# A change to a kernel

A Trainium2 kernel in Tile. Each change is traced through the code before it is run; then its result is given, and at the end why.

## The inputs

From the reference program:

~~~python
kernel_name = 'mk_early_fusion_d2_tok_img256_23ad08'
~~~

The reference program's inputs, by name, type and shape:

~~~text
x: float32 [16, 1, 336, 336]
txt: float32 [16, 128, 256]
L0_tok_conv_w: float32 [4, 1, 2, 2]
L0_tok_conv_b: float32 [4]
L0_tok_wq: float32 [256, 256]
L0_tok_bq: float32 [256]
L0_tok_wk: float32 [256, 256]
L0_tok_bk: float32 [256]
L0_tok_wv: float32 [256, 256]
L0_tok_bv: float32 [256]
L0_tok_wo: float32 [256, 256]
L0_tok_bo: float32 [256]
L0_attn_w_qkv: float32 [768, 256]
L0_attn_b_qkv: float32 [768]
L0_attn_rel_pos: float32 [8, 127]
L0_attn_w_out: float32 [256, 256]
L0_attn_b_out: float32 [256]
L0_ffn_gate_w: float32 [256, 8]
L0_ffn_gate_b: float32 [8]
L0_ffn_W1: float32 [8, 256, 512]
L0_ffn_b1: float32 [8, 512]
L0_ffn_W2: float32 [8, 512, 256]
L0_ffn_b2: float32 [8, 256]
L1_attn_Wk1: float32 [256, 256]
L1_attn_bk1: float32 [256]
L1_attn_Wk2: float32 [256, 64]
L1_attn_bk2: float32 [64]
L1_attn_Wq1: float32 [256, 256]
L1_attn_bq1: float32 [256]
L1_attn_Wq2: float32 [256, 64]
L1_attn_bq2: float32 [64]
L1_attn_Wv: float32 [256, 256]
L1_attn_bv: float32 [256]
L1_attn_ln_w: float32 [256]
L1_attn_ln_b: float32 [256]
L1_attn_Wo: float32 [256, 256]
L1_attn_bo: float32 [256]
L1_ffn_W_ih: float32 [1024, 256]
L1_ffn_W_hh: float32 [1024, 256]
L1_ffn_b_ih: float32 [1024]
L1_ffn_b_hh: float32 [1024]
L1_ffn_W_lin: float32 [2, 256]
L1_ffn_b_lin: float32 [2]
L1_ffn_fw_att: float32 [1, 256]
L1_ffn_bw_att: float32 [1, 256]
~~~

## The kernel

This version passes the check below. Parts that the changes do not touch are left out, as marked.

~~~python
from contextlib import ExitStack
import numpy as np
import concourse.bass as bass
import concourse.tile as tile
from concourse import mybir
from concourse.masks import make_identity
from concourse._compat import with_exitstack
F32 = mybir.dt.float32
AF = mybir.ActivationFunctionType
ALU = mybir.AluOpType
AX = mybir.AxisListType
PSUM = bass.MemoryType.PSUM
D = 256
T = 569
NIMG = 441
NH = 8
E = 8
HID = 512
EPS = 1e-5
PI_BELOW = 3.1415925
ROUND = 12582912.0
NC = 9
COLS = NC * 128
_COL_WIDTHS = [
    ("conv_w", 16), ("conv_b", 4), ("bq", 2), ("bk", 2), ("qb", 2), ("kb", 2),
    ("bk1", 2), ("bq1", 2), ("bk2", 1), ("bq2", 1), ("ln_w", 2), ("ln_b", 2),
    ("freq", 1), ("off", 1), ("isq", NC), ("early", 2),
]
COL = {}
_n = 0
for _name, _w in _COL_WIDTHS:
# ... lines 32 to 39 stand in the diff
REGION = [8 * 128 * len(g) + TILE for g in GROUPS]
TILES = [(2 * 8 * 128 * len(g) + E * (TILE - 1)) // TILE for g in GROUPS]
WPACK = 2 * HID + 4 + 4 * D + D
ROW = {n: i * D for i, n in enumerate(["bv", "bo", "vb", "b_out"])}
NROW = 4 * D
FLOW = {n: i * D for i, n in enumerate(["l1_bv", "l1_bo", "fw", "bw"])}
FLOW["b_lin"] = 4 * D
FLOW["gate_b"] = FLOW["b_lin"] + 2
FLOW["tile_no"] = FLOW["gate_b"] + E
FLOW["region"] = FLOW["tile_no"] + max(TILES)
NFLOW = FLOW["region"] + len(GROUPS) * E
def time_of_rows():
# ... lines 52 to 59 stand in the diff
        tok[at : at + 64] = np.concatenate([544 + np.arange(25), np.full(7, -1), np.arange(32)])
    return seq, tok
UNITS = np.arange(D).reshape(4, 2, 32).transpose(1, 0, 2).reshape(-1)
@with_exitstack
def kernel_body(ctx: ExitStack, tc: tile.TileContext, a: dict, out: bass.AP):
    nc = tc.nc
    NB = out.shape[0]
    NP = NB // 2
    const = ctx.enter_context(tc.tile_pool(name="const", bufs=1))
    ident = const.tile([128, 128], F32, name="ident")
    make_identity(nc, ident)
# ... lines 71 to 73 left out
    nc.scalar.dma_start(flow, a["flow"].to_broadcast([128, NFLOW]))
    mhalf = const.tile([128, NC], F32, name="mhalf")
    nc.vector.memset(mhalf, -0.5)
    def col(name, i=0, lo=0, hi=128):
        return cols[lo:hi, COL[name] + i : COL[name] + i + 1]
    def row(name, n=D, lo=0, hi=128):
        return rows[lo:hi, ROW[name] : ROW[name] + n]
    def frow(name, n=D, at=0):
        return flow[:, FLOW[name] + at : FLOW[name] + at + n]
    first_part = ExitStack()
    hp = first_part.enter_context(tc.tile_pool(name="hp", bufs=1))
    rows = hp.tile([128, NROW], F32, name="rows")
    nc.scalar.dma_start(rows, a["rows"].to_broadcast([128, NROW]))
    H = [hp.tile([128, NC, D], F32, name=f"h{p}") for p in range(NP)]
    for p in range(NP):
        nc.gpsimd.memset(H[p][:, 8, :], 0.0)
# ... lines 90 to 93 left out
    def row_stats(pool, src, n, name, tag="", bufs=2):
        mv = pool.tile([128, n, 2], F32, name=name + "_mv", tag="mv" + tag, bufs=bufs)
        for c in range(n):
            st = pool.tile([128, 6], F32, name=f"{name}_st{c}", tag="st", bufs=4)
            nc.vector.bn_stats(st, src[:, c, :])
            nc.vector.bn_aggr(mv[:, c, :], st)
        rstd = pool.tile([128, n], F32, name=name + "_rstd", tag="rstd" + tag, bufs=bufs)
        nc.gpsimd.tensor_scalar(rstd, mv[:, :, 1], EPS, None, ALU.add)
        nc.gpsimd.tensor_tensor(rstd, rstd, mhalf[:, :n], ALU.pow)
        return mv, rstd
    def norm_rows(pool, src, c, mv, rstd, name, bufs=3, to=None):
        xn = pool.tile([128, D], F32, name=name, tag="xn", bufs=bufs) if to is None else to
        nc.vector.tensor_scalar(
            xn, src[:, c, :], mv[:, c, 0:1], rstd[:, c : c + 1], ALU.subtract, ALU.mult
        )
        return xn
    def normed_columns(pool, psum, p, name, xT_bufs=1, also=None, keep=None):
        xT = pool.tile([128, 2, COLS], F32, name=name + "_xT", tag="xT", bufs=xT_bufs)
        mv, rstd = row_stats(pool, H[p], NC, name)
        for c0 in range(0, NC, 2):
            n = min(2, NC - c0)
            tr = psum.tile([128, 2, 2, 128], F32, name=f"{name}_tr{c0}", tag="tr")
            for j in range(n):
                xn = norm_rows(
                    pool, H[p], c0 + j, mv, rstd, f"{name}_xn{c0 + j}",
# ... lines 119 to 122 left out
                for k in range(2):
                    nc.tensor.transpose(tr[:, j, k, :], xn[:, k * 128 : (k + 1) * 128], ident)
            nc.scalar.copy(
# ... lines 126 to 129 left out
    with ExitStack() as st:
        wp = st.enter_context(tc.tile_pool(name="tok_w", bufs=1))
        wk = st.enter_context(tc.tile_pool(name="tok", bufs=1))
        ps = st.enter_context(tc.tile_pool(name="tok_ps", bufs=2, space=PSUM))
# ... lines 134 to 138 left out
        taps = load_taps(0)
        wq = load_kxn(wp, "tok_wq", 2, D)
        wkk = load_kxn(wp, "tok_wk", 2, D)
        wv = load_kxn(wp, "tok_wv", 2, D)
        wo = load_kxn(wp, "tok_wo", 2, D)
# ... lines 144 to 150 stand in the diff
            nonlocal n_evac
            n_evac += 1
            if n_evac % 2:
                nc.scalar.copy(o, i)
            else:
                nc.vector.tensor_copy(o, i)
        def features(p, s, F):
# ... lines 158 to 160 left out
            for c in range(4):
# ... lines 162 to 170 left out
                pt = ps.tile([128, 4, 128], F32, name=f"ft{b}_{c}", tag="ft", bufs=2)
                for i, (m, k, t0) in enumerate(whole):
                    nc.tensor.transpose(
                        pt[:, i, :112], F[:, s, c, m * 64 : m * 64 + 128], ident[:112, :112]
                    )
                    evac(fT[:, k, t0 : t0 + 110], pt[:, i, :110])
                for i, (m, k, half, t0, n, at) in enumerate(halves):
                    if c % 2 == 0:
                        src = pt[0:64, 0, at : at + n]
                    else:
                        nc.tensor.transpose(
                            pt[0:64, 2 + i, :112], F[:, s, c, m * 64 : m * 64 + 64], ident[:112, :112]
                        )
                        src = pt[0:64, 2 + i, at : at + n]
                    evac(fT[half : half + 64, k, t0 : t0 + n], src)
            return fT
        for p in range(NP):
            F = wk.tile([112, 2, 4, D], F32, name=f"F{p}", tag="F", bufs=1)
            for c in range(4):
                nc.vector.tensor_scalar(
                    F[:, :, c, :], taps[:, :, 0, :], col("conv_w", 4 * c, 0, 112),
                    col("conv_b", c, 0, 112), ALU.mult, ALU.add,
                )
                for i in range(1, 4):
                    nc.vector.scalar_tensor_tensor(
                        F[:, :, c, :], taps[:, :, i, :], col("conv_w", 4 * c + i, 0, 112),
                        F[:, :, c, :], ALU.mult, ALU.add,
# ... lines 198 to 203 stand in the diff
                QT = wk.tile([128, 2, 512], F32, name=f"tQT{b}", tag="QT", bufs=1)
                KT = wk.tile([128, 2, 512], F32, name=f"tKT{b}", tag="KT", bufs=1)
                V = wk.tile([128, 4, D], F32, name=f"tV{b}", tag="V", bufs=1)
                for ec in range(2):
                    for w, dst, bias in ((wq, QT, "bq"), (wkk, KT, "bk")):
                        mm = ps.tile([128, 512], F32, name=f"{bias}mm{b}_{ec}", tag="mm", bufs=3)
                        for k in range(2):
                            nc.tensor.matmul(
                                mm, w[:, k, ec * 128 : (ec + 1) * 128], fT[:, k, :],
                                start=(k == 0), stop=(k == 1),
                            )
                        if dst is QT:
                            nc.vector.tensor_scalar(
                                QT[:, ec, :], mm, col("bq", ec), 1.0 / 16.0, ALU.add, ALU.mult
                            )
                        else:
                            nc.scalar.activation(KT[:, ec, :], mm, AF.Identity, bias=col("bk", ec))
                for c in range(4):
                    mm = ps.tile([128, 512], F32, name=f"vmm{b}_{c}", tag="mm", bufs=3)
                    for k in range(2):
                        nc.tensor.matmul(
                            mm[:, :D], fT[:, k, c * 128 : (c + 1) * 128], wv[:, k, :],
                            start=(k == 0), stop=(k == 1),
                        )
                    nc.vector.tensor_tensor(V[:, c, :], mm[:, :D], row("bv"), ALU.add)
                PT = wk.tile([128, 4, 512], F32, name=f"tPT{b}", tag="PT", bufs=1)
                for c in range(4):
                    sc = ps.tile([128, 512], F32, name=f"tsc{b}_{c}", tag="sc", bufs=2)
                    for ec in range(2):
                        nc.tensor.matmul(
                            sc[:, :NIMG], QT[:, ec, c * 128 : (c + 1) * 128], KT[:, ec, :NIMG],
                            start=(ec == 0), stop=(ec == 1),
                        )
                    nmax = wk.tile([128, 1], F32, name=f"nmax{b}_{c}", tag="nmax", bufs=4)
                    nc.vector.tensor_reduce(nmax, sc[:, :NIMG], AX.X, ALU.max, negate=True)
# ... lines 239 to 241 left out
                    nc.scalar.activation(
                        P[:, :NIMG], sc[:, :NIMG], AF.Exp, bias=nmax, accum_out=ssum
                    )
                    rs = wk.tile([128, 1], F32, name=f"rs{b}_{c}", tag="rs", bufs=4)
                    nc.vector.reciprocal(rs, ssum)
                    nc.vector.tensor_scalar(P[:, :NIMG], P[:, :NIMG], rs, None, ALU.mult)
                    pt = ps.tile([128, 4, 128], F32, name=f"tpt{b}_{c}", tag="pt", bufs=1)
# ... lines 249 to 255 stand in the diff
                        nc.tensor.matmul(
# ... lines 257 to 274 stand in the diff
    HD = [dram.tile([128, NC, D], F32, name=f"HD{p}") for p in range(NP)]
    XS = [dram.tile([E * r + TILE, D], F32, name=f"XS{g}") for g, r in enumerate(REGION)]
    YS = [dram.tile([n * TILE, D], F32, name=f"YS{g}") for g, n in enumerate(TILES)]
    route = tc.alloc_tile_pool(name="route", bufs=1, side="right")
    picked = route.tile([128, NP, 2, NC, E], F32, name="picked")
    share = route.tile([128, NP, 2, NC], F32, name="share")
    slot = route.tile([128, NP, 2, NC], F32, name="slot")
    place0 = route.tile([128, NG, E], F32, name="place0")
    nc.vector.tensor_copy(place0.rearrange("p g e -> p (g e)"), frow("region", NG * E))
    before = route.tile([128, E, E], F32, name="before")
# ... lines 285 to 297 left out
    for g in range(NG):
# ... lines 299 to 301 left out
    def send_rows(p, wk, ps):
        XN = wk.tile([128, NC, D], F32, name=f"XN{p}", tag="XN", bufs=2)
        xT = normed_columns(wk, _Tagged(ps, 2), p, f"b{p}", keep=XN)
        gp = ps.tile([128, NC, E], F32, name=f"gp{p}", tag="rt", bufs=1)
# ... lines 306 to 312 left out
        nc.vector.tensor_tensor(
            pr, gp, frow("gate_b", E).unsqueeze(1).to_broadcast([128, NC, E]), ALU.add
        )
        red = wk.tile([128, NC], F32, name=f"red{p}", tag="red", bufs=1)
        over = red.unsqueeze(2).to_broadcast([128, NC, E])
# ... lines 318 to 324 left out
        own = pr.unsqueeze(3).to_broadcast([128, NC, E, E])
# ... lines 326 to 336 left out
        both = wk.tile([128, NC, E], F32, name=f"both{p}", tag="both", bufs=1)
# ... lines 338 to 341 left out
        for g, cs in enumerate(GROUPS):
# ... lines 343 to 349 left out
        for g, cs in enumerate(GROUPS):
# ... lines 351 to 354 left out
        for of, to in ((pr, share), (place, slot)):
# ... lines 356 to 359 left out
        at = wk.tile([128, 2, NC], mybir.dt.int32, name=f"at{p}", tag="at", bufs=2)
# ... lines 361 to 367 left out
    with ExitStack() as st:
        wp = st.enter_context(tc.tile_pool(name="win_w", bufs=1))
        wk = st.enter_context(tc.tile_pool(name="win", bufs=2))
        ps = st.enter_context(tc.tile_pool(name="win_ps", bufs=1, space=PSUM))
# ... lines 372 to 387 left out
        for p in range(NP):
            xT = normed_columns(wk, _Tagged(ps, 2), p, f"a{p}")
            for third in range(3):
                kb = KB[n_third % 2]
                n_third += 1
                cs = slice(third * 384, third * 384 + 384)
                QT = wk.tile([128, 2, 384], F32, name=f"QT{p}_{third}", tag="QT")
                for ec in range(2):
                    mm = ps.tile([128, 384], F32, name=f"q{p}_{third}_{ec}", tag="mm", bufs=2)
# ... lines 397 to 402 left out
                    mm = ps.tile([128, 384], F32, name=f"k{p}_{third}_{ec}", tag="mm", bufs=2)
# ... lines 404 to 414 left out
                V = wk.tile([128, 3, D], F32, name=f"V{p}_{third}", tag="V")
                for j in range(3):
                    c = 3 * third + j
                    mm = ps.tile([128, 384], F32, name=f"v{p}_{c}", tag="mm", bufs=2)
# ... lines 419 to 424 left out
                for j in range(3):
                    c = 3 * third + j
                    pb = PB[c % 2]
                    sc = ps.tile([128, NH, 64], F32, name=f"sc{p}_{c}", tag="sc", bufs=1)
                    for ec in range(2):
                        for w in range(2):
                            nc.tensor.matmul(
                                sc[64 * w : 64 * w + 64, 4 * ec : 4 * ec + 4, :],
                                QT[:, ec, j * 128 + 64 * w : j * 128 + 64 * w + 64],
                                kb[:, ec, 2 * j + w, :, :],
                                start=True, stop=True,
                            )
                    S = wk.tile([128, NH, 64], F32, name=f"S{p}_{c}", tag="S")
                    nc.vector.scalar_tensor_tensor(
                        S, sc, 32 ** -0.5, relm if c == 8 else rel, ALU.mult, ALU.add
                    )
                    mx = wk.tile([128, NH], F32, name=f"mx{p}_{c}", tag="mx", bufs=3)
                    nc.vector.tensor_reduce(mx, S, AX.X, ALU.max)
                    nc.gpsimd.tensor_tensor(
                        S, S, mx.unsqueeze(2).to_broadcast([128, NH, 64]), ALU.subtract
                    )
                    nc.scalar.activation(S, S, AF.Exp)
                    sm = wk.tile([128, NH], F32, name=f"sm{p}_{c}", tag="sm", bufs=3)
                    nc.vector.tensor_reduce(sm, S, AX.X, ALU.add)
                    rs = wk.tile([128, NH], F32, name=f"rs{p}_{c}", tag="rs", bufs=3)
                    nc.vector.reciprocal(rs, sm)
                    for w in range(2):
                        q = slice(64 * w, 64 * w + 64)
                        (nc.vector if w == 0 else nc.gpsimd).tensor_tensor(
                            pb[q, :, q], S[q], rs[q].unsqueeze(2).to_broadcast([64, NH, 64]), ALU.mult
                        )
                    PT = wk.tile([128, NH, 128], F32, name=f"PT{p}_{c}", tag="PT")
                    for g in range(2):
                        tr = ps.tile([128, 4, 128], F32, name=f"ptr{p}_{c}_{g}", tag="tr", bufs=2)
                        for i in range(4):
                            nc.tensor.transpose(tr[:, i, :], pb[:, 4 * g + i, :], ident)
                        nc.scalar.copy(PT[:, 4 * g : 4 * g + 4, :], tr)
                    av = ps.tile([128, 2, 128], F32, name=f"av{p}_{c}", tag="av", bufs=1)
                    for h in range(NH):
                        r = h % 4
                        nc.tensor.matmul(
                            av[32 * r : 32 * r + 32, h // 4, :], V[:, j, 32 * h : 32 * h + 32],
                            PT[:, h, :], start=True, stop=True,
                        )
                    AT = wk.tile([128, 2, 128], F32, name=f"AT{p}_{c}", tag="AT")
                    nc.vector.tensor_copy(AT, av)
                    ob = ps.tile([128, D], F32, name=f"ob{p}_{c}", tag="ob", bufs=1)
                    for ec in range(2):
                        nc.tensor.matmul(
                            ob, AT[:, ec, :], wout[:, ec, :], start=(ec == 0), stop=(ec == 1)
                        )
                    o = wk.tile([128, D], F32, name=f"o{p}_{c}", tag="o")
# ... lines 477 to 490 stand in the diff
    wl = load_kxn(ls, "W_lin", 2, 2, nc.scalar)
    sums = ls.tile([128, 3, 128], F32, name="sums")
    nc.scalar.dma_start(sums, a["sums"].rearrange("p (i n) -> p i n", i=3))
    rowA = ls.tile([128, D], F32, name="rowA")
    rowB = ls.tile([128, D], F32, name="rowB")
    nc.gpsimd.tensor_tensor(rowA, frow("fw"), frow("bw"), ALU.subtract)
    nc.gpsimd.tensor_scalar(rowA, rowA, 0.5, None, ALU.mult)
    nc.gpsimd.tensor_scalar(rowB, frow("bw"), 0.5, None, ALU.mult)
# ... lines 499 to 507 left out
    for k in range(2):
        for gate in (0, 1, 3):
            v = gate_columns(Whh[:, k, :], gate)
            nc.gpsimd.tensor_scalar(v, v, 0.5, None, ALU.mult)
    bg = ExitStack()
    l1w = bg.enter_context(tc.tile_pool(name="l1w", bufs=1))
    mo = bg.enter_context(tc.tile_pool(name="moe", bufs=2))
    wk = bg.enter_context(tc.tile_pool(name="pha", bufs=1))
    Wih = load_kxn(l1w, "W_ih", 2, 4 * D)
    LB = l1w.tile([128, 4 * D], F32, name="LB")
    with tc.tile_pool(name="lb", bufs=1) as lbp:
        b2 = lbp.tile([128, 4 * D], F32, name="LB2")
        nc.scalar.dma_start(LB, a["lstm_b"][0].to_broadcast([128, 4 * D]))
        nc.scalar.dma_start(b2, a["lstm_b"][1].to_broadcast([128, 4 * D]))
        nc.gpsimd.tensor_tensor(LB, LB, b2, ALU.add)
    for v in (Wih[:, 0, :], Wih[:, 1, :], LB):
        v = gate_columns(v, 2)
        nc.gpsimd.tensor_scalar(v, v, 2.0, None, ALU.mult)
    l1 = {}
    for n in ("Wk1", "Wq1", "Wv", "Wo"):
        l1[n] = load_kxn(l1w, n, 2, D)
    for n in ("Wk2", "Wq2"):
        t = l1w.tile([128, 2, 2, 64], F32, name=n)
        for i in range(2):
            nc.sync.dma_start(t[:, :, i, :], a[n].rearrange("(k p) n -> p k n", p=128))
# ... lines 533 to 539 stand in the diff
    def experts(g):
        NT, most = TILES[g], E * REGION[g]
        count = mo.tile([128, E], F32, name=f"count{g}", tag="count", bufs=1)
        nc.vector.tensor_tensor(
            count, place0[:, g, :], frow("region", E, g * E), ALU.subtract
        )
        need = mo.tile([128, E], F32, name=f"need{g}", tag="need", bufs=1)
        nc.vector.tensor_scalar(need, count, 1.0 / TILE, 0.5 - 0.5 / TILE, ALU.mult, ALU.add)
# ... lines 548 to 556 left out
        nc.vector.tensor_tensor(
            past, frow("tile_no", NT).unsqueeze(2).to_broadcast([128, NT, E]),
            end[:, 1:].unsqueeze(1).to_broadcast([128, NT, E]), ALU.is_ge,
# ... lines 560 to 562 left out
        nc.vector.tensor_tensor(
            past, past, need.unsqueeze(1).to_broadcast([128, NT, E]), ALU.mult
# ... lines 565 to 568 left out
        nc.vector.tensor_scalar(first, first, float(TILE), None, ALU.mult)
        nc.vector.scalar_tensor_tensor(
            first, expert, float(REGION[g]), first, ALU.mult, ALU.add
# ... lines 572 to 577 left out
        nc.vector.scalar_tensor_tensor(
            shift, end[:, :E], float(TILE), frow("region", E, g * E), ALU.mult, ALU.subtract
        )
        for c in GROUPS[g]:
            part = mo.tile([128, NP, 2, E], F32, name=f"ypart{c}", tag="ypart", bufs=1)
# ... lines 583 to 594 left out
        for e in range(E):
            at = planned(2 * NT + e, most - TILE)
            fill(g, nc.sync.dma_start(
                XS[g][bass.ds(at, TILE), :].rearrange("(i p) d -> p i d", p=128), zeros
            ))
        for j in range(NT):
            at = planned(j, most)
            e = planned(NT + j, E - 1)
            xs = mo.tile([128, 2, D], F32, name=f"xs{g}_{j}", tag="xs")
            nc.sync.dma_start(xs, XS[g][bass.ds(at, TILE), :].rearrange("(i p) d -> p i d", p=128))
            w = mo.tile([128, WPACK], F32, name=f"w{g}_{j}", tag="w")
            nc.sync.dma_start(w, a["wpack"][bass.ds(e, 1)].rearrange("e p n -> (e p) n"))
# ... lines 607 to 610 left out
            tr = bank(f"xtr{g}_{j}", "mo", 2).rearrange("p (k n) -> p k n", k=2)
            for k in range(2):
                for i in range(2):
                    nc.tensor.transpose(
                        tr[:, k, 128 * i : 128 * i + 128], xs[:, i, 128 * k : 128 * k + 128], ident
# ... lines 616 to 619 left out
            for half in range(2):
                hp = bank(f"hp{g}_{j}_{half}", "mo", 2).rearrange("p (i n) -> p i n", i=2)
                for i in range(2):
                    hc = 2 * half + i
# ... lines 624 to 628 left out
                for i in range(2):
                    hc = 2 * half + i
                    nc.scalar.activation(hT[:, hc, :], hp[:, i, :], AF.Gelu, bias=b1[:, hc : hc + 1])
            y = bank(f"y{g}_{j}", "mo", 2).rearrange("p (i n) -> p i n", i=2)
# ... lines 633 to 635 left out
                        y[:, i, :], hT[:, hc, 128 * i : 128 * i + 128], w2[:, hc, :],
                        start=(hc == 0), stop=(hc == 3),
                    )
            ys = mo.tile([128, 2, D], F32, name=f"ys{g}_{j}", tag="ys")
            nc.vector.tensor_tensor(ys, y, b2.unsqueeze(1).to_broadcast([128, 2, D]), ALU.add)
# ... lines 641 to 647 stand in the diff
            st = wk.tile([128, 6], F32, name=f"{name}_st{c}", tag="st", bufs=2)
            nc.vector.bn_stats(st, src[:, c, :])
# ... lines 650 to 657 stand in the diff
        nc.gpsimd.tensor_tensor(rstd[:, :n], rstd[:, :n], mhalf[:, :n], ALU.pow)
        if scale is not None:
            nc.gpsimd.tensor_scalar(rstd[:, :n], rstd[:, :n], scale, None, ALU.mult)
        return mv, rstd
    def norm(src, n, mv, rstd, name):
        xn = wk.tile([128, 2, D], F32, name=name, tag=name[0] + "xn")
        for c in range(n):
            nc.vector.tensor_scalar(
                xn[:, c, :], src[:, c, :], mv[:, c, 0:1], rstd[:, c : c + 1],
                ALU.subtract, ALU.mult,
            )
        return xn
    def turn(xn, n, name):
        tr = bank(name).rearrange("p (k n) -> p k n", k=2)
        for c in range(n):
            for k in range(2):
                nc.tensor.transpose(
# ... lines 675 to 686 stand in the diff
                    out=y, out_offset=None, in_=YS[[g for g in range(NG) if c in GROUPS[g]][0]],
                    in_offset=bass.IndirectOffsetOnAxis(ap=yat[:, p, i, c : c + 1], axis=0),
                )
                nc.vector.scalar_tensor_tensor(
                    h[:, j, :], y, share[:, p, i, c : c + 1], h[:, j, :], ALU.mult, ALU.add
                )
        mv, rstd = stats(h, n, f"f{u}")
        xn = norm(h, n, mv, rstd, f"fxn{u}")
        hb = wk.tile([128, 2, D], F32, name=f"fhb{u}", tag="hb")
        nc.gpsimd.tensor_tensor(hb[:, :n], h[:, :n], xn[:, :n], ALU.add)
# ... lines 697 to 703 stand in the diff
        nc.scalar.copy(xT[:, :, :N], turn(xn, n, f"ftr{u}"))
        g = {}
        for name in ("k", "q"):
            e = bank(f"e{name}{u}").rearrange("p (k n) -> p k n", k=2)
            g[name] = wk.tile([128, 2, 256], F32, name=f"g{name}{u}", tag="g", bufs=2)
# ... lines 709 to 714 left out
            for oc in range(2):
                nc.scalar.activation(
                    g[name][:, oc, :N], e[:, oc, :N], AF.Gelu, bias=col(f"b{name}1", oc)
                )
        v = bank(f"v{u}").rearrange("p (k n) -> p k n", k=2)
# ... lines 720 to 725 left out
        nc.vector.tensor_tensor(
            V[:, at : at + n, :], v[:, :n, :],
            frow("l1_bv").unsqueeze(1).to_broadcast([128, n, D]), ALU.add,
        )
        z = bank(f"z{u}").rearrange("p (k n) -> p k n", k=2)
        y = wk.tile([128, 2, 256], F32, name=f"fy{u}", tag="fy")
        for i, name in enumerate(("k", "q")):
# ... lines 733 to 737 left out
        for i, name in enumerate(("k", "q")):
            nc.scalar.activation(y[:, i, :N], z[:, i, :N], AF.Tanh, bias=col(f"b{name}2"))
        y = y[:, :, :N]
        nc.vector.tensor_scalar(y, y, col("freq"), col("off"), ALU.mult, ALU.add)
        w = wk.tile([128, 2, 256], F32, name=f"fw{u}", tag="fw")[:, :, :N]
# ... lines 743 to 786 stand in the diff
        nT = wk.tile([128, 2, 256], F32, name=f"nT{u}", tag="nT")
        for k in range(2):
            nc.vector.tensor_scalar(
                nT[:, k, :N], tr[:, k, :], col("ln_w", k), col("ln_b", k), ALU.mult, ALU.add
            )
        po = bank(f"po{u}").rearrange("p (k n) -> p k n", k=2)
        for j in range(n):
            for k in range(2):
                nc.tensor.matmul(
                    po[:, j, :], nT[:, k, j * 128 : (j + 1) * 128], l1["Wo"][:, k, :],
# ... lines 797 to 812 stand in the diff
        nc.scalar.copy(xT[:, :, :N], turn(xn, n, f"dtr{u}"))
        xps = {}
        for j in range(n):
            xps[j] = wk.tile([128, 4 * D], F32, name=f"xps{u}_{j}", tag="xps")
            for half in range(2):
                at_n = slice(512 * half, 512 * half + 512)
                mm = bank(f"xm{u}_{j}_{half}")
                for k in range(2):
                    nc.tensor.matmul(
                        mm, xT[:, k, j * 128 : (j + 1) * 128], Wih[:, k, at_n],
# ... lines 823 to 861 stand in the diff
    nc.vector.memset(run["act"][:, 192:], 0.0)
    tail = {}
    def steps(j, u, n):
        xp = XP[run["unit"] % 2]
        for q in range(4):
            nc.sync.dma_start(xp[32 * q : 32 * q + NB, :n, :], XPD[j][q, :, u : u + n, :])
        X = ls.tile([128, 2, STEPS, NB], F32, name=f"X{run['unit']}", tag="X", bufs=4)
        gates = {}
        def begin(t):
            gates[t] = ps.tile([128, 512], F32, name=f"g{j}_{u}_{t}", tag="g", bufs=2)
            nc.tensor.matmul(
                gates[t][:, :D], ident, xp[:, t, :], start=True, stop=(j, u, t) == (0, 0, 0)
            )
        with tc.manual_schedule(engines=order):
            begin(0)
            for t in range(n):
                g = gates.pop(t)
                at = f"{j}_{u}_{t}"
                if run["before"] is not None:
                    for k in range(2):
                        for q in range(4):
                            nc.tensor.matmul(
                                g[32 * q : 32 * q + NB, :D], run["before"][:, k, :],
# ... lines 885 to 889 left out
                nc.scalar.activation(act[:, :192], g[:, :192], AF.Tanh, scale=0.5)
                to = ls.tile([128, 64], F32, name=f"to{at}", tag="to", bufs=3)
                nc.scalar.activation(to, g[:, 192:D], AF.Tanh, scale=0.5)
                ab = ls.tile([128, 2, 64], F32, name=f"ab{at}", tag="ab", bufs=2)
                nc.vector.scalar_tensor_tensor(
                    ab, act[:, :128].rearrange("p (g x) -> p g x", g=2), 1.0,
                    act[:, 128:].rearrange("p (g x) -> p g x", g=2), ALU.add, ALU.mult,
                )
                act = ls.tile([128, 4 * 64], F32, name=f"act{at}", tag="act", bufs=3)
                nc.vector.scalar_tensor_tensor(
                    act[:, 192:], ab[:, 1, :], 0.5, ab[:, 0, :], ALU.mult, ALU.add
                )
                cT = ls.tile([128, 2, 32], F32, name=f"cT{at}", tag="cT", bufs=2)
                nc.vector.transpose(cT.rearrange("p k x -> p (k x)"), act[:, 192:])
                toT = ls.tile([128, 2, 32], F32, name=f"toT{at}", tag="toT", bufs=2)
                nc.vector.transpose(toT.rearrange("p k x -> p (k x)"), to)
                th = ls.tile([128, 2, NB], F32, name=f"th{at}", tag="th", bufs=2)
# ... lines 907 to 913 left out
    def sums_of(j, u, n, X):
        unit, m = run["unit"] - 1, NB * n
        same, earlier = sums[:, 0, :], sums[:, 1, :]
        hf = ls.tile([128, D], F32, name=f"hf{unit}", tag="hf", bufs=3)
        nc.sync.dma_start(
            hf[:m], HF[j][u : u + n].rearrange("t b d -> (t b) d")
        )
        acc = ps.tile([128, 512], F32, name=f"fin{unit}", tag="fin", bufs=1)
# ... lines 922 to 925 left out
        nc.vector.scalar_tensor_tensor(
            lg[:m], acc[:m, D : D + 2], 0.5, frow("b_lin", 2)[:m], ALU.mult, ALU.add
# ... lines 928 to 930 left out
        for k in range(2):
            nc.tensor.matmul(
                acc[:m, :D].rearrange("p (q k x) -> p k q x", k=2, q=4)[:, k], xk[k], ident,
# ... lines 934 to 936 left out
        nc.vector.tensor_scalar(w[:m], acc[:m, :D], gate[:m], None, ALU.mult)
        wa = ls.tile([128, D], F32, name=f"wa{unit}", tag="wa", bufs=2)
        nc.gpsimd.tensor_tensor(wa[:m], w[:m], rowA[:m], ALU.mult)
        nc.gpsimd.tensor_tensor(w[:m], w[:m], rowB[:m], ALU.mult)
# ... lines 941 to 954 left out
        nc.vector.tensor_tensor(o[:m], acc[:m, D:], hf[:m], ALU.add)
        if "O" not in tail:
            nc.sync.dma_start(PD[unit], o)
    def lstm(j):
        for u, n in UNITS_OF[j]:
# ... lines 960 to 985 stand in the diff
    nc.tensor.matmul(total[:, :D], one, tail["w"][:NB], start=False, stop=True)
    T1 = op.tile([128, D], F32, name="T1")
    nc.scalar.copy(T1, total[:, :D])
    last = ps.tile([128, 512], F32, name="last", tag="fin", bufs=1)
    nc.tensor.matmul(last[:NB, :D], same[:, :NB], WB, start=True, stop=False)
    nc.tensor.matmul(last[:NB, :D], ident[:NB, :NB], tail["w"][:NB], start=False, stop=True)
    O, full = tail["O"], T // STEPS
    nc.vector.tensor_tensor(O[:NB, full, :], O[:NB, full, :], last[:NB, :D], ALU.add)
    nc.sync.dma_start(out[:, full * STEPS, :], O[:NB, full, :])
    for i, u0 in enumerate(range(0, full, 12)):
        u1 = min(u0 + 12, full)
        cut = u0 + 2 * (u1 - u0) // 3
        for eng, lo, hi in ((nc.vector, u0, cut), (nc.gpsimd, cut, u1)):
            eng.tensor_tensor(
                O[:, lo:hi, :], O[:, lo:hi, :],
                T1.unsqueeze(1).to_broadcast([128, hi - lo, D]), ALU.add,
            )
        for b in range(NB):
            (nc.sync, nc.scalar)[b % 2].dma_start(
                out[b, u0 * STEPS : u1 * STEPS, :].rearrange("(u t) d -> t u d", t=STEPS),
                O[b::NB, u0:u1, :],
# ... lines 1007 to 1009 left out
        self.pool, self.bufs = pool, bufs
    def tile(self, shape, dtype, **kw):
        return self.pool.tile(shape, dtype, bufs=self.bufs, **kw)
def layouts(i):
    f = {k: np.asarray(v) for k, v in i.items()}
# ... lines 1015 to 1017 left out
    pad = np.zeros((nb, 4, 112 * D), np.float32)
    pad[:, :, :28224] = taps
    a["taps"] = pad.reshape(nb, 4, 112, D).transpose(0, 2, 1, 3)
    a["txt"] = f["txt"]
    for n in ("wq", "wk", "wv", "wo"):
# ... lines 1023 to 1025 left out
    at = np.arange(64)[:, None] - np.arange(64)[None, :] + 63
    a["rel"] = f["L0_attn_rel_pos"][:, at].transpose(1, 0, 2)
# ... lines 1028 to 1041 left out
    a["lstm_b"] = np.stack([gates(f["L1_ffn_" + n])[:, 0] for n in ("b_ih", "b_hh")])[:, None, :]
    a["W_lin"] = f["L1_ffn_W_lin"].T[UNITS]
    seq, tok = time_of_rows()
    cols = np.zeros((128, NCOL), np.float32)
# ... lines 1046 to 1049 left out
    def every(v):
        return np.repeat(v.reshape(1, -1), 128, 0)
# ... lines 1052 to 1059 left out
    for n in ("bk2", "bq2"):
        put(n, split(np.concatenate([f["L1_attn_" + n]] * 2)))
    half = np.arange(128) % 64 // 16
    put("freq", (2.0 ** half)[:, None])
    put("off", np.where(np.arange(128) < 64, 0.5, 0.0)[:, None])
    put("isq", split(1.0 / np.sqrt(64.0 * (np.maximum(tok, 0) + 1))))
    half = np.arange(128) % 64
    put("early", np.stack([(seq[1024:] == at) & (half >= 32) for at in range(2)], 1))
    a["cols"] = cols
    a["rows"] = np.concatenate(
        [f["L0_tok_bv"], f["L0_tok_bo"], f["L0_attn_b_qkv"][2 * D :], f["L0_attn_b_out"]]
    )[None, :]
    a["flow"] = np.concatenate(
        [f["L1_attn_bv"], f["L1_attn_bo"], f["L1_ffn_fw_att"].reshape(-1),
         f["L1_ffn_bw_att"].reshape(-1), f["L1_ffn_b_lin"], f["L0_ffn_gate_b"],
         np.arange(max(TILES), dtype=np.float32)]
        + [r * np.arange(E, dtype=np.float32) for r in REGION]
    )[None, :]
    group = np.concatenate([np.zeros(25), np.ones(7), np.full(32, 2)])
    apart = np.where(group[:, None] == group[None, :], 0.0, -1e30)
    a["wmask"] = np.concatenate([apart, apart]).astype(np.float32)
# ... lines 1081 to 1087 stand in the diff
    one = np.arange(128)[:, None] == rb[None, :]
    a["sums"] = np.concatenate([same, same & (rt[:, None] < rt[None, :]), one], 1).astype(
        np.float32
    )
    return {k: np.ascontiguousarray(v) for k, v in a.items()}
def kernel(**inputs):
    import concourse.bacc as _bacc
    from concourse.bass_utils import run_bass_kernel_spmd as _run
    arrays = {f"in_{n}": v for n, v in layouts(inputs).items()}
    nb = inputs["x"].shape[0]
    nc = _bacc.Bacc("TRN2", target_bir_lowering=False, num_devices=1)
    args = {
        n[3:]: nc.dram_tensor(n, v.shape, mybir.dt.from_np(v.dtype), kind="ExternalInput").ap()
        for n, v in arrays.items()
# ... lines 1102 to 1107 left out
~~~

## The check

Each version is built for the chip and then run in the instruction-level simulator with its race detector on. The run must end, and the outputs must be finite and agree with the reference within bounds. A version can fail by a data race, a semaphore race, a deadlock, NaN or inf, wrong values, a read of memory that it has not written, or a refusal by the build. The simulator fills memory that was never written with NaN and refuses most reads of bytes that still belong to an earlier tile. Tile gives a tile its slot at its first write; tiles of one tag take their slots in the order in which the code first writes them, while other ready work may be reordered; a deadlock over slots is found when the kernel is built.

## Change 1, to the kernel above

~~~diff
--- before.py
+++ after.py
@@ -32,8 +32,8 @@
     COL[_name] = _n
     _n += _w
 NCOL = _n
-GROUPS = [[8], [0, 4], [1, 5], [2, 6], [3, 7]]
-BLOCKS = [(0, 32)] + [(32 + 128 * i, 128) for i in range(4)] + [(544, 25)]
+GROUPS = [[8, 0, 1, 2, 3, 4, 5, 6, 7]]
+BLOCKS = [(0, 32)] + [(32 + 64 * i, 64) for i in range(8)] + [(544, 25)]
 STEPS = 8
 UNITS_OF = [[(u, min(STEPS, n - u)) for u in range(0, n, STEPS)] for _, n in BLOCKS]
 TILE = 256
@@ -52,8 +52,8 @@
     seq = np.zeros(COLS, np.int64)
     tok = np.zeros(COLS, np.int64)
     for c in range(8):
-        seq[c * 128 : (c + 1) * 128] = c // 4
-        tok[c * 128 : (c + 1) * 128] = 32 + 128 * (c % 4) + np.arange(128)
+        seq[c * 128 : (c + 1) * 128] = np.arange(128) // 64
+        tok[c * 128 : (c + 1) * 128] = 32 + 64 * c + np.arange(128) % 64
     for s in range(2):
         at = 1024 + 64 * s
         seq[at : at + 64] = s
@@ -144,7 +144,8 @@
         for p in range(NP):
             for s in range(2):
                 txt = a["txt"][2 * p + s]
-                nc.sync.dma_start(H[p][25:128, 4 * s + 3, :], txt[0:103, :])
+                nc.sync.dma_start(H[p][64 * s + 25 : 64 * s + 64, 6, :], txt[0:39, :])
+                nc.sync.dma_start(H[p][64 * s : 64 * s + 64, 7, :], txt[39:103, :])
                 nc.sync.dma_start(H[p][64 * s : 64 * s + 25, 8, :], txt[103:128, :])
         n_evac = 0
         def evac(o, i):
@@ -198,6 +199,7 @@
                     )
             if p + 1 < NP:
                 taps = load_taps(p + 1)
+            AT = {}
             for s in range(2):
                 b = 2 * p + s
                 fT = features(p, s, F)
@@ -249,7 +251,7 @@
                     for t in range(4):
                         nc.tensor.transpose(pt[:, t, :], P[:, t * 128 : (t + 1) * 128], ident)
                     nc.scalar.copy(PT[:, :, c * 128 : (c + 1) * 128], pt)
-                AT = wk.tile([128, 2, 512], F32, name=f"tAT{b}", tag="AT", bufs=1)
+                AT[s] = wk.tile([128, 2, 512], F32, name=f"tAT{b}", tag="AT", bufs=3)
                 for ec in range(2):
                     mm = ps.tile([128, 512], F32, name=f"avmm{b}_{ec}", tag="mm", bufs=3)
                     for t in range(4):
@@ -257,18 +259,20 @@
                             mm, V[:, t, ec * 128 : (ec + 1) * 128], PT[:, t, :],
                             start=(t == 0), stop=(t == 3),
                         )
-                    nc.scalar.copy(AT[:, ec, :], mm)
-                for c, r0, t0, n in [(4 * s + j, 0, 32 + 128 * j, 128) for j in range(3)] + [
-                    (4 * s + 3, 0, 416, 25), (8, 64 * s + 32, 0, 32)
-                ]:
-                    mm = ps.tile([128, 512], F32, name=f"omm{b}_{c}", tag="mm", bufs=3)
-                    for ec in range(2):
+                    nc.scalar.copy(AT[s][:, ec, :], mm)
+            for c, r0, t0, n in [(c, 0, 32 + 64 * c, 64) for c in range(6)] + [
+                (6, 0, 416, 25), (8, 32, 0, 32)
+            ]:
+                mm = ps.tile([128, 512], F32, name=f"omm{p}_{c}", tag="mm", bufs=3)
+                for ec in range(2):
+                    for s in range(2):
                         nc.tensor.matmul(
-                            mm[r0 : r0 + n, :D], AT[:, ec, t0 : t0 + n], wo[:, ec, :],
-                            start=(ec == 0), stop=(ec == 1),
-                        )
+                            mm[64 * s + r0 : 64 * s + r0 + n, :D], AT[s][:, ec, t0 : t0 + n],
+                            wo[:, ec, :], start=(ec == 0), stop=(ec == 1),
+                        )
+                for lo, hi in [(0, 128)] if n == 64 else [(r0, r0 + n), (64 + r0, 64 + r0 + n)]:
                     nc.vector.tensor_tensor(
-                        H[p][r0 : r0 + n, c, :], mm[r0 : r0 + n, :D], row("bo", D, r0, r0 + n), ALU.add
+                        H[p][lo:hi, c, :], mm[lo:hi, :D], row("bo", D, lo, hi), ALU.add
                     )
     NG = len(GROUPS)
     dram = ctx.enter_context(tc.tile_pool(name="dram", bufs=1, space=bass.MemoryType.DRAM))
@@ -477,14 +481,16 @@
                     nc.vector.tensor_tensor(o, ob, row("b_out"), ALU.add)
                     nc.gpsimd.tensor_tensor(H[p][:, c, :], H[p][:, c, :], o, ALU.add)
             nc.sync.dma_start(HD[p], H[p])
-            send_rows(p, wk, ps)
+            if p:
+                send_rows(p - 1, wk, ps)
+        send_rows(NP - 1, wk, ps)
     first_part.close()
     HB = [dram.tile([128, NC, D], F32, name=f"HB{p}") for p in range(NP)]
     HF = [dram.tile([n, NB, D], F32, name=f"HF{j}") for j, (_, n) in enumerate(BLOCKS)]
     XPD = [dram.tile([4, NB, n, D], F32, name=f"XPD{j}") for j, (_, n) in enumerate(BLOCKS)]
-    PHD = [dram.tile([128, 2, 128], F32, name=f"PHD{p}") for p in range(NP)]
-    VD = [dram.tile([128, D], F32, name=f"VD{p}") for p in range(NP)]
-    PD = [dram.tile([128, D], F32, name=f"PD{u}") for u in range(sum(map(len, UNITS_OF[:4])))]
+    PHD = dram.tile([128, 2, NP * 128], F32, name="PHD")
+    VD = dram.tile([128, NP, D], F32, name="VD")
+    PD = [dram.tile([128, D], F32, name=f"PD{u}") for u in range(sum(map(len, UNITS_OF[:-2])))]
     ls = ctx.enter_context(tc.tile_pool(name="lstm", bufs=1))
     ps = ctx.enter_context(tc.tile_pool(name="flow_ps", bufs=1, space=PSUM))
     Whh = load_kxn(ls, "W_hh", 2, 4 * D, nc.scalar)
@@ -533,7 +539,7 @@
         l1[n] = t
     masks = l1w.tile([128, 2, 128], F32, name="masks")
     nc.sync.dma_start(masks, a["masks"].rearrange("p (i n) -> p i n", i=2))
-    S = [l1w.tile([128, D], F32, name=f"S{b}") for b in range(NB)]
+    S = [l1w.tile([128, 2, D], F32, name=f"S{p}") for p in range(NP)]
     yat = l1w.tile([128, NP, 2, NC], mybir.dt.int32, name="yat")
     def bank(name, tag="mm", bufs=3):
         return ps.tile([128, 512], F32, name=name, tag=tag, bufs=bufs)
@@ -641,7 +647,6 @@
             nc.sync.dma_start(
                 YS[g][j * TILE : (j + 1) * TILE, :].rearrange("(i p) d -> p i d", p=128), ys
             )
-            yield
     def stats(src, n, name, scale=None):
         mv = wk.tile([128, 2, 2], F32, name=name + "_mv", tag="mv", bufs=2)
         for c in range(n):
@@ -650,8 +655,7 @@
             nc.vector.bn_aggr(mv[:, c, :], st)
         rstd = wk.tile([128, 2], F32, name=name + "_rstd", tag="rstd", bufs=2)
         if scale is not None:
-            nc.gpsimd.tensor_scalar(rstd[:, :n], mv[:, :n, 1], scale, None, ALU.mult)
-            nc.gpsimd.tensor_scalar(rstd[:, :n], rstd[:, :n], scale, None, ALU.mult)
+            nc.gpsimd.tensor_scalar(rstd[:, :n], mv[:, :n, 1], scale, scale, ALU.mult, ALU.mult)
             nc.gpsimd.tensor_scalar(rstd[:, :n], rstd[:, :n], EPS, None, ALU.add)
         else:
             nc.gpsimd.tensor_scalar(rstd[:, :n], mv[:, :n, 1], EPS, None, ALU.add)
@@ -675,12 +679,12 @@
                     tr[:, k, c * 128 : (c + 1) * 128], xn[:, c, k * 128 : (k + 1) * 128], ident
                 )
         return tr[:, :, : n * 128]
-    def front(p, cs, PHI, V, at):
-        n, u = len(cs), f"{p}_{cs[0]}"
+    def front(items, PHI, V, at):
+        n, u = len(items), "{}_{}".format(*items[0])
         h = wk.tile([128, 2, D], F32, name=f"fh{u}", tag="h", bufs=2)
-        for j, c in enumerate(cs):
+        for j, (p, c) in enumerate(items):
             nc.sync.dma_start(h[:, j, :], HD[p][:, c, :])
-        for j, c in enumerate(cs):
+        for j, (p, c) in enumerate(items):
             for i in range(2):
                 y = wk.tile([128, D], F32, name=f"yg{u}_{j}_{i}", tag="yg", bufs=4)
                 nc.gpsimd.indirect_dma_start(
@@ -697,7 +701,7 @@
         nc.gpsimd.tensor_tensor(
             hb[:, :n], hb[:, :n], frow("l1_bo").unsqueeze(1).to_broadcast([128, n, D]), ALU.add
         )
-        for j, c in enumerate(cs):
+        for j, (p, c) in enumerate(items):
             nc.sync.dma_start(HB[p][:, c, :], hb[:, j, :])
         N = n * 128
         xT = wk.tile([128, 2, 256], F32, name=f"fxT{u}", tag="xT")
@@ -743,44 +747,49 @@
         nc.vector.tensor_scalar(w, y, 0.5, ROUND, ALU.mult, ALU.add)
         nc.vector.tensor_scalar(w, w, ROUND, -2.0, ALU.subtract, ALU.mult)
         nc.gpsimd.tensor_tensor(PHI[:, :, at * 128 : at * 128 + N], y, w, ALU.add)
-    def back(p, cs, PHI, V, at, late=False):
-        n, u = len(cs), f"{p}_{cs[0]}_{late}"
+    def back(items, PHI, V, at, late=False):
+        n, u = len(items), "{}_{}_{}".format(*items[0], late)
+        c8 = items[0][1] == 8
         r = bank(f"r{u}").rearrange("p (k n) -> p k n", k=2)
-        for j, c in enumerate(cs):
+        sc = bank(f"sc{u}").rearrange("p (j i n) -> p j i n", j=2, i=2)
+        for j in range(n):
             key = PHI[:, 0, (at + j) * 128 : (at + j + 1) * 128]
+            nc.tensor.matmul(
+                sc[:, j, 0, :], key, PHI[:, 1, (at + j) * 128 : (at + j + 1) * 128],
+                start=True, stop=True,
+            )
+            if not late:
+                nc.tensor.transpose(sc[:, j, 1, :], key, ident)
+        w = wk.tile([128, 2, 128], F32, name=f"w{u}", tag="w")
+        mask = masks[:, 1 if c8 else 0, :].unsqueeze(1).to_broadcast([128, n, 128])
+        nc.vector.tensor_tensor(w[:, :n], sc[:, :n, 0, :], mask, ALU.mult)
+        if not late:
+            kT = wk.tile([128, 2, 128], F32, name=f"kT{u}", tag="kT")
+            nc.scalar.copy(kT[:, :n], sc[:, :n, 1, :])
+        for j, (p, c) in enumerate(items):
             query = PHI[:, 1, (at + j) * 128 : (at + j + 1) * 128]
-            sc = bank(f"sc{u}_{j}")
-            nc.tensor.matmul(sc[:, :128], key, query, start=True, stop=True)
-            w = wk.tile([128, 128], F32, name=f"w{u}_{j}", tag="w", bufs=2)
-            nc.vector.tensor_tensor(w, sc[:, :128], masks[:, 1 if c == 8 else 0, :], ALU.mult)
-            if c < 8:
-                reads = [(r[:, j, :], query, S[2 * p + c // 4])]
-            elif late:
-                reads = [
-                    (r[64 * s : 64 * s + 64, j, :], query[:, 64 * s : 64 * s + 64], S[2 * p + s])
-                    for s in range(2)
-                ]
+            reads = not c8 or late
+            nc.tensor.matmul(r[:, j, :], w[:, j, :], V[:, at + j, :], start=True, stop=not reads)
+            for s in range(2 if reads else 0):
+                half = slice(64 * s, 64 * s + 64)
+                nc.tensor.matmul(r[half, j, :], query[:, half], S[p][:, s, :], start=False, stop=True)
+        for j, (p, c) in enumerate(items if not late else []):
+            ds = bank(f"ds{u}_{j}").rearrange("p (k n) -> p k n", k=2)
+            for s in range(2):
+                if c8:
+                    own = wk.tile([128, D], F32, name=f"own{u}_{j}_{s}", tag="own")
+                    nc.gpsimd.tensor_scalar(own, V[:, at + j, :], col("early", s), None, ALU.mult)
+                    nc.tensor.matmul(ds[:, s, :], kT[:, j, :], own, start=True, stop=True)
+                else:
+                    half = slice(64 * s, 64 * s + 64)
+                    nc.tensor.matmul(
+                        ds[:, s, :], kT[half, j, :], V[half, at + j, :], start=True, stop=True
+                    )
+            if c8:
+                nc.scalar.copy(S[p], ds)
             else:
-                reads = []
-            nc.tensor.matmul(r[:, j, :], w, V[:, at + j, :], start=True, stop=not reads)
-            for o, q, state in reads:
-                nc.tensor.matmul(o, q, state, start=False, stop=True)
-            if not late:
-                nc.tensor.transpose(sc[:, 128:256], key, ident)
-                kT = wk.tile([128, 128], F32, name=f"kT{u}_{j}", tag="kT", bufs=2)
-                nc.scalar.copy(kT, sc[:, 128:256])
-                ds = bank(f"ds{u}_{j}").rearrange("p (k n) -> p k n", k=2)
-                if c < 8:
-                    nc.tensor.matmul(ds[:, 0, :], kT, V[:, at + j, :], start=True, stop=True)
-                    state = S[2 * p + c // 4]
-                    nc.vector.tensor_tensor(state, state, ds[:, 0, :], ALU.add)
-                else:
-                    for s in range(2):
-                        own = wk.tile([128, D], F32, name=f"own{u}_{s}", tag="own", bufs=2)
-                        nc.gpsimd.tensor_scalar(own, V[:, at, :], col("early", s), None, ALU.mult)
-                        nc.tensor.matmul(ds[:, s, :], kT, own, start=True, stop=True)
-                        nc.scalar.copy(S[2 * p + s], ds[:, s, :])
-        mv, rstd = stats(r, n, f"r{u}", col("isq", cs[0]))
+                nc.vector.tensor_tensor(S[p], S[p], ds, ALU.add)
+        mv, rstd = stats(r, n, f"r{u}", col("isq", items[0][1]))
         xn = norm(r, n, mv, rstd, f"rxn{u}")
         tr = turn(xn, n, f"rtr{u}")
         N = n * 128
@@ -797,16 +806,15 @@
                     start=(k == 0), stop=(k == 1),
                 )
         h = wk.tile([128, 2, D], F32, name=f"bh{u}", tag="bh")
-        for j, c in enumerate(cs):
+        for j, (p, c) in enumerate(items):
             nc.sync.dma_start(h[:, j, :], HB[p][:, c, :])
         nc.vector.tensor_tensor(h[:, :n], po[:, :n, :], h[:, :n], ALU.add)
-        if cs[0] < 8:
-            goes = [(1 + cs[0], 2 * p + s, s, 0, 128) for s in range(2)]
-        else:
-            goes = [(5 if late else 0, 2 * p + s, 0, 64 * s + (0 if late else 32), 25 if late else 32)
-                    for s in range(2)]
-        for block, b, j, r0, m in goes:
-            nc.sync.dma_start(HF[block][:, b, :], h[r0 : r0 + m, j, :])
+        block, r0, m = (len(BLOCKS) - 1, 0, 25) if late else (0, 32, 32) if c8 else (1 + items[0][1], 0, 64)
+        for j, (p, c) in enumerate(items):
+            for s in range(2):
+                nc.sync.dma_start(
+                    HF[block][:, 2 * p + s, :], h[64 * s + r0 : 64 * s + r0 + m, j, :]
+                )
         mv, rstd = stats(h, n, f"d{u}")
         xn = norm(h, n, mv, rstd, f"dxn{u}")
         xT = wk.tile([128, 2, 256], F32, name=f"dxT{u}", tag="dxT")
@@ -823,39 +831,36 @@
                         start=(k == 0), stop=(k == 1),
                     )
                 nc.vector.tensor_tensor(xps[j][:, at_n], mm, LB[:, at_n], ALU.add)
-            for block, b, i, r0, m in goes:
-                if i == j:
+            p = items[j][0]
+            in_rows = xps[j].rearrange("t (q d) -> t q d", q=4)
+            if m == 64:
+                nc.sync.dma_start(
+                    XPD[block][:, 2 * p : 2 * p + 2].rearrange("q s t d -> (s t) q d"), in_rows
+                )
+            else:
+                for s in range(2):
                     nc.sync.dma_start(
-                        XPD[block][:, b].rearrange("q t d -> t q d"),
-                        xps[j][r0 : r0 + m, :].rearrange("t (q d) -> t q d", q=4),
+                        XPD[block][:, 2 * p + s].rearrange("q t d -> t q d"),
+                        in_rows[64 * s + r0 : 64 * s + r0 + m],
                     )
     def phasors(i):
-        cs = [8] if i == 8 else [i, 4 + i]
-        n = len(cs)
-        per = 8 // n
-        for p0 in range(0, NP, per):
-            PHI = wk.tile([128, 2, 8 * 128], F32, name=f"PHI{i}_{p0}", tag="PHI")
-            V = wk.tile([128, 8, D], F32, name=f"V{i}_{p0}", tag="V")
-            for p in range(p0, p0 + per):
-                front(p, cs, PHI, V, n * (p - p0))
-                yield
-            nc.scalar.activation(PHI, PHI, AF.Sin, scale=PI_BELOW)
-            for p in range(p0, p0 + per):
-                at = n * (p - p0)
-                if i == 8:
-                    nc.sync.dma_start(PHD[p], PHI[:, :, at * 128 : (at + 1) * 128])
-                    nc.sync.dma_start(VD[p], V[:, at, :])
-                back(p, cs, PHI, V, at)
-                yield
+        PHI = wk.tile([128, 2, NP * 128], F32, name=f"PHI{i}", tag="PHI")
+        V = wk.tile([128, NP, D], F32, name=f"V{i}", tag="V")
+        for p in range(0, NP, 2):
+            front([(p, i), (p + 1, i)], PHI, V, p)
+        nc.scalar.activation(PHI, PHI, AF.Sin, scale=PI_BELOW)
+        if i == 8:
+            nc.sync.dma_start(PHD, PHI)
+            nc.sync.dma_start(VD, V)
+        for p in range(0, NP, 2):
+            back([(p, i), (p + 1, i)], PHI, V, p)
     def last_tokens():
-        PHI = wk.tile([128, 2, 8 * 128], F32, name="PHI_late", tag="PHI")
-        V = wk.tile([128, 8, D], F32, name="V_late", tag="V")
-        for p in range(NP):
-            nc.sync.dma_start(PHI[:, :, p * 128 : (p + 1) * 128], PHD[p])
-            nc.sync.dma_start(V[:, p, :], VD[p])
-        for p in range(NP):
-            back(p, [8], PHI, V, p, late=True)
-            yield
+        PHI = wk.tile([128, 2, NP * 128], F32, name="PHI_late", tag="PHI")
+        V = wk.tile([128, NP, D], F32, name="V_late", tag="V")
+        nc.sync.dma_start(PHI, PHD)
+        nc.sync.dma_start(V, VD)
+        for p in range(0, NP, 2):
+            back([(p, 8), (p + 1, 8)], PHI, V, p, late=True)
     order = {mybir.EngineType.PE, mybir.EngineType.DVE, mybir.EngineType.Activation}
     run = {"unit": 0, "act": None, "before": None}
     run["act"] = ls.tile([128, 4 * 64], F32, name="act_init", tag="act", bufs=3)
@@ -960,26 +965,23 @@
             with tc.high_priority():
                 X = steps(j, u, n)
             sums_of(j, u, n, X)
-    def finish(work):
-        for _ in work:
-            pass
-    finish(experts(0))
-    finish(phasors(8))
+    for g in range(NG):
+        experts(g)
+    phasors(8)
     lstm(0)
-    for i in range(4):
-        finish(experts(i + 1))
-        finish(phasors(i))
-        if i < 3:
+    for i in range(8):
+        phasors(i)
+        if i < 7:
             lstm(i + 1)
-    finish(last_tokens())
+    last_tokens()
     bg.close()
     route.release()
     op = ctx.enter_context(tc.tile_pool(name="out", bufs=1))
     tail["O"] = op.tile([128, sum(map(len, UNITS_OF)), D], F32, name="O")
     for u in range(len(PD)):
         nc.sync.dma_start(tail["O"][:, u, :], PD[u])
-    lstm(4)
-    lstm(5)
+    lstm(8)
+    lstm(9)
     same, one = sums[:, 0, :], sums[:NB, 2, :]
     total = ps.tile([128, 512], F32, name="total", tag="fin", bufs=1)
     nc.tensor.matmul(total[:, :D], same, WB, start=True, stop=False)
@@ -1081,7 +1083,8 @@
     a["strict"] = (np.arange(128)[:, None] < np.arange(128)[None, :]).astype(np.float32)
     ks, kt, kh = seq[1024:, None], tok[1024:, None], half[:, None] >= 32
     seen = (ks == ks.T) & (kh == kh.T) & (kt >= 0) & (kt <= kt.T)
-    tri = np.arange(128)[:, None] <= np.arange(128)[None, :]
+    own = np.arange(128) // 64
+    tri = (np.arange(128)[:, None] <= np.arange(128)[None, :]) & (own[:, None] == own[None, :])
     a["masks"] = np.concatenate([tri, seen], 1).astype(np.float32)
     rt, rb = np.divmod(np.arange(128), nb)
     same = rb[:, None] == rb[None, :]
~~~

### Trace

1. Hunks in order.
- `GROUPS` becomes one group of 9 chunks and `BLOCKS` 10 blocks; sizes `REGION`, `TILES`, `NFLOW`, `XS`, `YS` follow.
- `time_of_rows`: chunk c holds 64 tokens of sequence 0 on rows 0..63 and 64 of sequence 1 on rows 64..127.
- Text loads into `H` chunks 6, 7, 8.
- `AT` becomes a dict, tag `AT` bufs 3; the `omm` projection (PSUM tag `mm`) covers both sequences.
- `send_rows` runs one pair late.
- `PHD`, `VD` become single DRAM tiles; `PD` grows.
- `S` becomes `[128, 2, D]` per pair.
- The `yield` lines go; `stats` fuses two GpSimd multiplies.
- `front` and `back` take `(p, c)` items; new PSUM use of `sc`, `r`, `ds` (tag `mm`, bufs 3); new `HF` and `XPD` stores.
- `phasors`, `last_tokens`, the driver loop and the `tri` mask.

2. Constants. `REGION` = 8·128·9 + 256 = 9472. `TILES` = (18432 + 8·255)//256 = 79, so `NFLOW` = 1024 + 2 + 8 + 79 + 8 = 1121. The factor 8 means NP = 8, NB = 16, and `range(0, NP, 2)` pairs evenly. `BLOCKS` sums to 32 + 512 + 25 = 569. Units: 4 + 64 + 4 = 72, `full` = 71. `PD` holds 4 + 7·8 = 60 units, which are blocks 0..7, exactly those run by `lstm(0)` and `lstm(1..7)` before `O` exists. `planned` and its table of 2·79 + 8 entries are left out and cannot be checked.

3. Is every row of `H` written? Chunk 6 starts at token 416: local rows 0..24 are image tokens 416..440, from the entry `(6, 0, 416, 25)`; rows 25..63 are `txt[0:39]`. Chunk 7 is tokens 480..543, text 39..102, 64 rows. Chunk 8 has `txt[103:128]` on 0..24, the memset on 25..31, tokens 0..31 on 32..63. Chunks 0..5 come from `t0 = 32 + 64 * c`. Coverage is complete.

4. Do the two `omm` groups clear each other's bits? Order is ec0 s0 (start, partitions 0..63), ec0 s1 (start, 64..127), ec1 s0, ec1 s1. The Trainium skill, "PSUM — Partial Sum Buffer", states that a first matmul clears bits over the bank only on the quadrants it writes, and that groups in different quadrants are independent. Quadrants here: {0,1} against {2,3}; for chunk 6, 0 against 2; for chunk 8, `r0 = 32` gives 32..63 and 96..127, quadrants 1 and 3. All operands start at partition 0 with K = 128, so one row tile writes. The evacuation reads only `(r0, r0 + n)` and `(64 + r0, 64 + r0 + n)`, the written rows. `AT[0]` and `AT[1]` are live together, two of three slots.

5. Delayed `send_rows`. At p = 0 nothing is sent; at p = 1 `send_rows(0)` reads `H[0]`, final since trip 0; the last call covers pair 7. `H` tiles are per pair and live until `first_part.close()`. Pairs are still sent in order 0..7, so running offsets keep their sequence.

6. `stats`: `(var · scale) · scale` with two pointer scalars of the same float32 column, SBUF only, on GpSimd. The value equals the old two steps. `isq` of `items[0][1]` is right for both items, as both have chunk i and `tok` is per row.

7. `back`, scores and reads. `sc` is one 2 KiB bank viewed `[j, i, 128]`. Each write is a single `start=True` matmul or transpose with full 128-partition operands; later starts clear bits but leave data, and nothing accumulates. `w` and `kT` are both read after all four writes, and Tile serializes the VectorE and ScalarE reads of the one bank. `tri` now also demands the same half, so sequences do not mix. For `r[:, 0, :]`: start over all quadrants, then `r[0:64]` and `r[64:128]` add `query[:, half]` times `S[p][:, s, :]`, K = 128; group j = 0 ends before j = 1 starts. `S[p]` is first written by `nc.scalar.copy(S[p], ds)` in `phasors(8)`, where `reads` is false, before `phasors(0)` reads it.

8. Slots of tag `mm` in `back`. First writes in code order: `sc`, `r`, `ds_0`, `ds_1`, then `rtr`. `sc` is released after `w` and `kT`, so `ds_1` takes its slot; `r` lives until `norm`, and `rtr` takes the slot `ds_0` frees after the add into `S`, which depends on nothing later. With `own` at the pool's bufs 1, each `own` waits for the previous matmul only. No cycle arises.

9. The `ds` matmuls for c < 8. `ds = bank(...)` is one tile `[128, 512]` float32, 2 KiB per partition, one bank. The line is `nc.tensor.matmul(ds[:, s, :], kT[half, j, :], V[half, at + j, :], start=True, stop=True)`. For s = 0 both operands start at partition 0 with K = 64 and write columns 0..255 on all 128 partitions. For s = 1 both start at partition 64 and write columns 256..511 on all 128 partitions. The Trainium skill, "TensorE: Matmul & The Clock Gate", states that the row position of the tile follows the operands' start partition and that matmuls in distinct row groups run concurrently, starting a few ns apart. So these are row tiles (0, 0) and (64, 0) of one 64-row mode, writing all four quadrants of the same bank.

10. Does anything order the two writes? They touch disjoint columns, so there is no data dependency. They are adjacent on TensorE: in the `else` branch nothing stands between s = 0 and s = 1, and the reader `nc.vector.tensor_tensor(S[p], S[p], ds, ALU.add)` comes after both. In-order start and end does not prevent overlap in time. Tile gives two TensorE instructions queue order only, which does not suffice across row tiles. The Trainium skill, "PSUM — Partial Sum Buffer", states that different row tiles may not use one bank at once, that software must synchronize them, and that such a pair on one bank and quadrant raises the collision error at four or more fp32 columns; here there are 256. The `c8` branch uses `kT[:, j, :]` and `own` over 128 partitions, one row tile, and in the earlier version `ds` was also written from full-height operands only. The conflict first appears in `phasors(0)`, `back([(0, 0), (1, 0)])`, j = 0, and recurs for every pair and chunk 0..7.

11. Remaining places. `HF[block][:, 2p+s, :]` takes 64, 32 or 25 rows, matching the block length for blocks 1..8, 0 and 9. The merged store views `XPD[4, NB, 64, D]` as `(s t)`: stride of s is 64·D, of t is D, so the merge is contiguous and matches rows 64s + t. `PHI` is `[128, 2, 1024]` and fully written by four `front` calls before `Sin`, and `PHD`, `VD` are written in `phasors(8)` before `last_tokens`. SBUF growth is 8 KiB for `AT` in the first part; the `tok` total cannot be formed, since lines 134 to 138 are left out. `S` stays at 16 KiB.

12. Weighing. The layout, masks, indices and slot counts close, and no printed line shows a refusal before the run; the left-out `planned` table and the space total remain small open risks. The one fault shown is the unsynchronized pair of row-tile matmuls into the single `ds` bank, present on every schedule. The forecast is that the version builds and is stopped in `phasors(0)` by a PSUM bank conflict.

Verdict before the run: it fails with a data race (chance of passing: 14 in 100).

### Result

The version failed with a data race.

~~~text
PsumBankConflict: PSUM bank conflict (core 0): PE WRITE(ds0_0_False_0_15380) and the earlier PE WRITE(ds0_0_False_0_15380) both use PSUM bank 2, partitions 0-31, and nothing orders them: the earlier instruction is PE instruction #5443 and engine PE is only synchronized with PE instructions through #5437. PSUM collision: two Tensor Engine matmuls from different row tiles (stationary operands at SBUF partitions 0 and 64, tiling mode 64x128) write the same PSUM bank quadrant (partitions 0-127 and 0-127) without ordering. The PE array runs different row tiles of one tiling mode concurrently; on trn2 this is NRT error 1004 (PSUM_COLLISION) at 4 or more fp32 columns per matmul and silently wrong sums at 1-2 columns.
Prior Instruction I-15381 :  PE Matmult out=[dt.float32@ds0_0_False_0_15380_set:[[512, 128], [1, 256]]] in=[dt.float32@V0_15030_set:[[2048, 64], [1, 256]], dt.float32@kT0_0_False_15372_set:[[256, 64], [1, 128]]] start_tensor_calc=True stop_tensor_calc=True tile_size=(64, 128) tile_position=(0, 0) 
Current Instruction I-15382 :  PE Matmult out=[dt.float32@ds0_0_False_0_15380_set+256:[[512, 128], [1, 256]]] in=[dt.float32@V0_15030_set+131072:[[2048, 64], [1, 256]], dt.float32@kT0_0_False_15372_set+16384:[[256, 64], [1, 128]]] start_tensor_calc=True stop_tensor_calc=True tile_size=(64, 128) tile_position=(64, 0)  update:S[PE_49]+=2
~~~

## Trying a fix

Steps 9 and 10 found this fault: I-15381 and I-15382 are the s = 0 and s = 1 matmuls of `ds0_0_False_0`, row tiles (0, 0) and (64, 0), both in bank 2. The repair must give each half its own PSUM tile, since two live tiles never share a bank.

~~~diff
--- before.py
+++ after.py
@@ -775,19 +775,17 @@
                 nc.tensor.matmul(r[half, j, :], query[:, half], S[p][:, s, :], start=False, stop=True)
         for j, (p, c) in enumerate(items if not late else []):
-            ds = bank(f"ds{u}_{j}").rearrange("p (k n) -> p k n", k=2)
             for s in range(2):
+                ds = bank(f"ds{u}_{j}_{s}")[:, :D]
                 if c8:
                     own = wk.tile([128, D], F32, name=f"own{u}_{j}_{s}", tag="own")
                     nc.gpsimd.tensor_scalar(own, V[:, at + j, :], col("early", s), None, ALU.mult)
-                    nc.tensor.matmul(ds[:, s, :], kT[:, j, :], own, start=True, stop=True)
+                    nc.tensor.matmul(ds, kT[:, j, :], own, start=True, stop=True)
+                    nc.scalar.copy(S[p][:, s, :], ds)
                 else:
                     half = slice(64 * s, 64 * s + 64)
                     nc.tensor.matmul(
-                        ds[:, s, :], kT[half, j, :], V[half, at + j, :], start=True, stop=True
+                        ds, kT[half, j, :], V[half, at + j, :], start=True, stop=True
                     )
-            if c8:
-                nc.scalar.copy(S[p], ds)
-            else:
-                nc.vector.tensor_tensor(S[p], S[p], ds, ALU.add)
+                    nc.vector.tensor_tensor(S[p][:, s, :], S[p][:, s, :], ds, ALU.add)
         mv, rstd = stats(r, n, f"r{u}", col("isq", items[0][1]))
         xn = norm(r, n, mv, rstd, f"rxn{u}")
~~~

Adjacent row tiles now write different banks, and a bank is reused only after the add or copy that reads it. The three `mm` slots suffice: `r` holds one until `norm`, and the four `ds` tiles alternate over the other two once `sc` is read. Every add needs only earlier matmuls, so no cycle arises. PSUM and SBUF sizes stay the same. Wrong values or a fault in later chunks, hidden so far, remain the main risk. Chance of passing: 86 in 100.

The patched version passed the check.

The pass confirms that separate `ds` banks remove the conflict and that no hidden fault showed; the patched version was not run on a chip. It cures the fault, since no adjacent row tiles share a bank. It gives up the joint add or copy, and the `ds` tiles of the second item of a call now wait for the adds or copies that read the first item's. "must give" is too strong: zero-masked full-height operands would do. "needs only earlier matmuls" omits earlier writes of `S[p]`.

## Why change 1 failed

The deciding rule is the one that step 10 takes from "PSUM — Partial Sum Buffer": different row tiles may not use one bank at once, and software must synchronize them. Before the change, `ds` was written from full 128-partition operands, one row tile, so queue order sufficed.

A chip run would be exposed to the same fault: that page records error 1004 at 4 or more fp32 columns per matmul, and each `ds` matmul writes 256. Neither version was run on a chip.

The trace in hindsight. The forecast before the run was right, and steps 9 and 10 decided it. Step 2 inferred NP = 8 from a factor in `REGION`; the partition stride 2048 of `V0` in the message, 8·256, confirms it. Steps 2 and 11 left two points open because their lines are left out, the `planned` table and the `tok` space total. The build accepted the kernel, which settles space, and the patched version, which leaves those lines alone, passed, which settles the table in the simulator. The trace named no second fault, and the passing run showed none.

To carry over. When a change slices matmul operands to start at different partitions, such as 0 and 64, check whether the outputs land in one PSUM bank on shared quadrants with no wait between the matmuls; disjoint columns do not separate row tiles, and TensorE queue order does not either.
